# A change to a kernel

A Trainium2 kernel in Tile. Each change is traced through the code before it is run; then its result is given, and at the end why.

## The inputs

From the reference program:

~~~python
kernel_name = 'mk_flamingo_gated_d2_seqx_r4_0fbf85'
~~~

The reference program's inputs, by name, type and shape:

~~~text
x: float32 [4, 512, 256]
ctx_1024: float32 [4, 512, 256]
g_xattn: float32 [2]
g_ffn: float32 [2]
L0_xattn_Wq: float32 [256, 256]
L0_xattn_bq: float32 [256]
L0_xattn_Wk: float32 [256, 256]
L0_xattn_bk: float32 [256]
L0_xattn_Wv: float32 [256, 256]
L0_xattn_bv: float32 [256]
L0_xattn_Wo: float32 [256, 256]
L0_xattn_bo: float32 [256]
L0_ffn_W1: float32 [1024, 256]
L0_ffn_b1: float32 [1024]
L0_ffn_W2: float32 [256, 1024]
L0_ffn_b2: float32 [256]
L1_xattn_Wq: float32 [256, 256]
L1_xattn_Wk: float32 [256, 256]
L1_xattn_Wv: float32 [256, 256]
L1_ffn_W_router: float32 [256, 4]
L1_ffn_W1: float32 [4, 256, 1024]
L1_ffn_b1: float32 [4, 1024]
L1_ffn_Wo: float32 [1024, 256]
L1_ffn_bo: float32 [256]
L1_ffn_ln_gamma: float32 [256]
L1_ffn_ln_beta: float32 [256]
~~~

## The kernel

This version passes the check below. Parts that the changes do not touch are left out, as marked.

~~~python
from contextlib import ExitStack
import numpy as np
import concourse.bass as bass
import concourse.tile as tile
from concourse import mybir
from concourse.bass import ts
# ... lines 7 to 12 stand in the diff
PSUM = bass.MemoryType.PSUM
ET = mybir.EngineType
P = 128
B, S, D = 4, 512, 256
H, DK = 16, 16
NT = S // P
NC = D // P
HG = 4
HP = 32
VW = DK + 1
FF, NF = 1024, 8
# ... lines 24 to 29 stand in the diff
def flamingo_kernel(ctx: ExitStack, tc: tile.TileContext, t: dict, out: bass.AP):
    nc = tc.nc
    ctx.enter_context(
# ... lines 33 to 39 stand in the diff
    def bank_psum(name):
        return ps.tile([P, 512], F32, tag="bank", name=name)
    x = [const.tile([P, NT, D], F32, tag=f"x{b}", name=f"x{b}") for b in range(B)]
    cT = [const.tile([P, NC, S], F32, tag=f"cT{b}", name=f"cT{b}") for b in range(B)]
    def load_batch(b):
        nc.sync.dma_start(out=x[b], in_=t["x"][b].rearrange("(n p) d -> p n d", p=P))
        nc.scalar.dma_start(out=cT[b], in_=t["ctxT"][b].rearrange("(c p) s -> p c s", p=P))
    def load_attn(layer):
        got = []
        for src in ("wq", "wk", "wv"):
            w = const.tile([P, NC, D], F32, tag=f"{src}{layer}", name=f"{src}{layer}")
            nc.sync.dma_start(out=w, in_=t[f"{src}{layer}"].rearrange("(c p) f -> p c f", p=P))
            got.append(w)
        return got
    load_batch(0)
    attn_w = [load_attn(0)]
    qkb = const.tile([P, 2, NC], F32, tag="qkb", name="qkb")
    nc.scalar.dma_start(out=qkb, in_=t["qkb"].rearrange("r p t -> p r t"))
    half = const.tile([P, 2], F32, tag="half", name="half")
    nc.scalar.dma_start(out=half, in_=t["half"])
    ext = const.tile([P, 2, 2, NT], F32, tag="ext", name="ext")
    nc.scalar.dma_start(out=ext, in_=t["ext"])
    rows = const.tile([P, 6, D], F32, tag="rows", name="rows")
    nc.scalar.dma_start(out=rows, in_=t["rows"].partition_broadcast(P))
    bv0, bo0, b20, bo1, gam1, bet1 = (rows[:, i, :] for i in range(6))
    gates = const.tile([P, 4], F32, tag="gates", name="gates")
    nc.scalar.dma_start(out=gates, in_=t["gates"].partition_broadcast(P))
    wo0 = const.tile([P, NC, D], F32, tag="wo0", name="wo0")
    nc.scalar.dma_start(out=wo0, in_=t["wo0"].rearrange("(c p) f -> p c f", p=P))
    b10 = const.tile([P, NF], F32, tag="b10", name="b10")
# ... lines 70 to 96 stand in the diff
    tg = const.tile([P, 4], F32, tag="tg", name="tg")
    nc.scalar.activation(tg, gates, AF.Tanh)
    gx0, gx1, gf0, gf1 = (tg[:, i : i + 1] for i in range(4))
    dec = const.tile([P, P], F32, tag="dec", name="dec")
    nc.gpsimd.iota(
        dec, pattern=[[1, P]], base=0, channel_multiplier=-1, allow_small_or_imprecise_dtypes=True
    )
    nc.scalar.activation(dec, dec, AF.Abs)
    nc.scalar.activation(dec, dec, AF.Exp, scale=-DECAY)
    for row, g in ((bo0, gx0), (b20, gf0), (gam1, gf1), (bet1, gf1)):
        nc.vector.tensor_scalar_mul(row, row, g)
    att = tc.tile_pool(name="att", bufs=2)
    act = att.__enter__()
    kpos = act.tile([P, S], F32, tag="p", name="kpos", bufs=5)
    nc.gpsimd.iota(
        kpos, pattern=[[1, S]], base=0, channel_multiplier=0, allow_small_or_imprecise_dtypes=True
    )
    bqk = const.tile([P, 2, NC, 2], F32, tag="bqk", name="bqk")
    for i in range(2):
        for e in range(2):
            nc.vector.tensor_scalar_mul(bqk[:, i, :, e], qkb[:, i, :], half[:, e : e + 1])
    kext = []
    for tt in range(NC):
        kext.append([])
        for e in range(2):
            kx = act.tile([P, S], F32, tag=f"kx{tt}{e}", name=f"kx{tt}{e}", bufs=1)
            beta = sml.tile([P, NT], F32, tag="beta", name=f"beta{tt}{e}")
            nc.vector.tensor_scalar(beta, ext[:, e, 1, :], bqk[:, 1, tt, e : e + 1], None, ALU.add)
            for kt in range(NT):
                nc.vector.tensor_scalar(
                    kx[:, ts(kt, P)], kpos[:, ts(kt, P)], ext[:, e, 0, kt : kt + 1],
                    beta[:, kt : kt + 1], ALU.mult, ALU.add,
                )
            kext[tt].append(kx)
    kone = const.tile([P, 2], F32, tag="kone", name="kone")
    nc.gpsimd.memset(kone, 1.0)
    nc.vector.tensor_tensor(kone, kone, half, ALU.subtract)
    VC = H * VW + HP - VW
    v_sb = []
    for i in range(2):
        v = act.tile([P, NT, VC + 1], F32, tag=f"v{i}", name=f"v{i}", bufs=1)
        nc.gpsimd.memset(v, 0.0)
        vh = v[:, :, 0 : H * VW].rearrange("p n (h w) -> p n h w", w=VW)
        for n in range(NT):
            nc.gpsimd.memset(vh[:, n, :, DK : DK + 1], 1.0)
        v_sb.append((v, vh))
    tok = sml.tile([P, NT], F32, tag="tokpos", name="tokpos", bufs=1)
    nc.gpsimd.iota(
        tok, pattern=[[-P, NT]], base=0, channel_multiplier=-1, allow_small_or_imprecise_dtypes=True
    )
    m_sb = []
    for layer in range(2):
        m_sb.append([])
        for e in range(2):
            m = act.tile([P, NT, HG, HP], F32, tag=f"m{layer}{e}", name=f"m{layer}{e}", bufs=1)
            nc.gpsimd.memset(m, 0.0)
            if layer == 0:
                for n in range(NT):
                    r = SPARE[e] + 1 + n
                    nc.gpsimd.memset(m[:, n, :, r : r + 1], -1.0)
                    nc.vector.tensor_copy(
                        m[:, n, :, r + NT : r + NT + 1],
                        tok[:, n : n + 1].unsqueeze(1).to_broadcast([P, HG, 1]),
                    )
            m_sb[layer].append(m)
    def quantize(flat, name):
        thr = sml.tile([P, 2], F32, tag="qthr", name=f"qthr_{name}")
        part = sml.tile([P, 1], F32, tag="qpart", name=f"qpart_{name}")
        def total():
            nc.vector.tensor_reduce(part, flat, AX.X, ALU.add, apply_absolute_value=True)
        def limits():
            tot = bank_psum(f"qtot_{name}")
            nc.tensor.matmul(tot[:, 0:1], lhsT=ones, rhs=part, start=True, stop=True)
            mean = sml.tile([P, 1], F32, tag="qmean", name=f"qmean_{name}")
            nc.vector.tensor_scalar(mean, tot[:, 0:1], 1.0 / (D * FF), 1e-5, ALU.mult, ALU.add)
            nc.vector.tensor_scalar(thr[:, 0:1], mean, 0.5, None, ALU.mult)
            nc.vector.tensor_scalar(thr[:, 1:2], mean, -0.5, None, ALU.mult)
# ... lines 174 to 199 stand in the diff
            )
    def transposed(src, dst, c, name):
        pt = bank_psum(f"pt_{name}{c}")
        for n in range(NT):
            nc.tensor.transpose(pt[:, ts(n, P)], src[:, n, ts(c, P)], ident)
        nc.scalar.copy(dst[:, c, :], pt)
    def residual(b, n2, aT, chunks, w, g, name):
        py = []
        def half_of(i):
            def run():
                if i == 0:
                    py.append(bank_psum(f"py_{name}{n2}").rearrange("p (i d) -> p i d", i=2))
                n = 2 * n2 + i
                for c in range(chunks):
                    nc.tensor.matmul(
                        py[0][:, i, :], lhsT=aT[:, c, ts(n, P)], rhs=w[:, c, :],
                        start=(c == 0), stop=(c == chunks - 1),
                    )
                if i == 1:
                    xs = x[b][:, 2 * n2 : 2 * n2 + 2, :]
                    nc.vector.scalar_tensor_tensor(xs, py[0], g, xs, ALU.mult, ALU.add)
            return run
        return [half_of(0), half_of(1)]
    groups = [(layer, b, g // 2, g % 2) for layer in range(2) for b in range(B) for g in range(4)]
    xTs, qs, ks, q2s, pos, os_ = {}, {}, {}, {}, {}, {}
    ps_exp = {}
    def prepare(layer, b):
        nm = f"a{layer}_{b}"
        st = {}
        def norm():
            st["xn"] = act.tile([P, NT, D], F32, tag="xn", name=f"xn_{nm}", bufs=2)
            layernorm(x[b], st["xn"], 1e-5, nm)
        def turn(c):
            def run():
                if c == 0:
                    xTs[layer, b] = act.tile([P, NC, S], F32, tag="xT", name=f"xT_{nm}", bufs=3)
                transposed(st["xn"], xTs[layer, b], c, nm)
            return run
        def values(n2):
            def run():
                wv = attn_w[layer][2]
                vh = v_sb[b % 2][1]
                pv = bank_psum(f"pv{nm}{n2}").rearrange("p (i d) -> p i d", i=2)
                for i in range(2):
                    n = 2 * n2 + i
                    for c in range(NC):
                        nc.tensor.matmul(
                            pv[:, i, :], lhsT=cT[b][:, c, ts(n, P)], rhs=wv[:, c, :],
                            start=(c == 0), stop=(c == NC - 1),
                        )
                for i in range(2):
                    to = vh[:, 2 * n2 + i, :, 0:DK]
                    of = pv[:, i, :].rearrange("p (h d) -> p h d", d=DK)
                    if layer == 0:
                        nc.vector.tensor_tensor(to, of, bv0.rearrange("p (h d) -> p h d", d=DK), ALU.add)
                    else:
                        nc.scalar.activation(to, of, AF.Relu)
            return run
        return [norm, turn(0), turn(1), values(0), values(1)]
    def project(layer, b, tt):
        nm = f"{layer}_{b}{tt}"
        wq, wk, _ = attn_w[layer]
        def product(w, src, name):
            pp = bank_psum(f"{name}{nm}")
            for c in range(NC):
                nc.tensor.matmul(
                    pp, lhsT=w[:, c, ts(tt, P)], rhs=src[:, c, :], start=(c == 0), stop=(c == NC - 1)
                )
            return pp
        def queries():
            pq = product(wq, xTs[layer, b], "pq")
            for e in range(2):
                q = act.tile([P, S], F32, tag="q", name=f"q{nm}{e}", bufs=4)
                if layer == 0:
                    nc.scalar.activation(
                        q, pq, AF.Identity, bias=bqk[:, 0, tt, e : e + 1], scale=half[:, e : e + 1]
# ... lines 276 to 279 left out
        def keys():
            pk = product(wk, cT[b], "pk")
            for e in range(2):
                k = act.tile([P, S], F32, tag="k", name=f"k{nm}{e}", bufs=5)
                if layer == 0:
                    nc.vector.scalar_tensor_tensor(
                        k, pk, half[:, e : e + 1], kext[tt][e], ALU.mult, ALU.add
                    )
                else:
                    nc.scalar.activation(
                        k, pk, AF.Relu, bias=kone[:, e : e + 1], scale=half[:, e : e + 1]
# ... lines 291 to 293 left out
    def score(out_, lhs, rhs, i, n):
        r = slice(i * HP, (i + 1) * HP)
        nc.tensor.matmul(out_, lhsT=lhs[r, ts(n, P)], rhs=rhs[r, :], start=True, stop=True)
    def maxima(v, i):
        g = groups[v // NT]
        n = v % NT
        pm = bank_psum(f"pm{v}{i}")
        score(pm, qs[g], ks[g], i, n)
        m = m_sb[g[0]][g[3]]
        nc.vector.tensor_reduce(m[:, n, i, SPARE[g[3]] : SPARE[g[3]] + 1], pm, AX.X, ALU.max)
    def shift(s):
        g = groups[s]
        m = m_sb[g[0]][g[3]]
        pm = bank_psum(f"pmT{s}")
        for n in range(NT):
            nc.tensor.transpose(pm[:, ts(n, P)], m[:, n].rearrange("p h w -> p (h w)"), ident)
        q2 = act.tile([P, S], F32, tag="q2", name=f"q2_{s}", bufs=2)
        nc.vector.tensor_tensor(q2, qs[g], pm, ALU.subtract)
        q2s[g] = q2
    def weights(u, pair):
        g = groups[u // NT]
        kt = u % NT
        p = act.tile([P, 2, S], F32, tag="p", name=f"p{u}{pair}", bufs=5)
        banks = []
        for i in range(2):
            psc = bank_psum(f"psc{u}{pair}{i}")
# ... lines 320 to 323 left out
        if g[0] == 0:
            d = p[:, :, ts(kt, P)]
            nc.gpsimd.tensor_tensor(d, d, dec.unsqueeze(1).to_broadcast([P, 2, P]), ALU.mult)
        ps_exp[u, pair] = p
    def weighted(u):
        layer, b, tt, e = groups[u // NT]
        kt = u % NT
        if kt == 0:
            pos[u // NT] = pso.tile([P, S], F32, tag="po", name=f"po{u // NT}")
# ... lines 333 to 339 left out
    def finish(s):
        layer, b, tt, e = groups[s]
        st = {}
        def keep():
            st["oT"] = act.tile([P, S], F32, tag="oT", name=f"oT{s}", bufs=2)
            nc.scalar.copy(st["oT"], pos[s])
        def divide():
            pn = bank_psum(f"pn{s}")
            for n in range(NT):
                nc.tensor.transpose(pn[:, ts(n, P)], st["oT"][:, ts(n, P)], ident)
            pn = pn.rearrange("p (n h w) -> p n h w", h=HG, w=HP)
            rec = sml.tile([P, NT, HG], F32, tag="rec", name=f"rec{s}")
            nc.vector.reciprocal(rec, pn[:, :, :, DK])
            if layer == 1:
                nc.vector.tensor_scalar_mul(rec, rec, gx1)
            if (tt, e) == (0, 0):
                os_[layer, b] = act.tile([P, NT, D], F32, tag="o", name=f"o{layer}_{b}", bufs=2)
            ov = os_[layer, b].rearrange("p n (t i e d) -> p n t i e d", t=NC, i=HG, e=2)
            nc.vector.tensor_tensor(
                ov[:, :, tt, :, e, :], pn[:, :, :, 0:DK],
                rec.unsqueeze(3).to_broadcast([P, NT, HG, DK]), ALU.mult,
            )
            if layer == 1 and (tt, e) == (1, 1):
                nc.gpsimd.tensor_tensor(x[b], x[b], os_[layer, b], ALU.add)
        return keep, divide
    def ffn0(b):
        st = {}
        def turn_o(c):
            def run():
                if c == 0:
                    st["oT"] = act.tile([P, NC, S], F32, tag="xT", name=f"oTT{b}", bufs=3)
                    nc.gpsimd.tensor_tensor(
                        x[b], x[b], bo0.unsqueeze(1).to_broadcast([P, NT, D]), ALU.add
                    )
                transposed(os_[0, b], st["oT"], c, f"o{b}")
            return run
        def late(k, n2, *args):
            def run():
                if (args[-1], n2) not in st:
                    st[args[-1], n2] = residual(b, n2, st[args[0]], *args[1:])
                st[args[-1], n2][k]()
            return run
        def norm():
            st["xn"] = act.tile([P, NT, D], F32, tag="xn", name=f"xn_f0_{b}", bufs=2)
            layernorm(x[b], st["xn"], 1e-5, f"f0_{b}")
            nc.gpsimd.tensor_tensor(
                x[b], x[b], b20.unsqueeze(1).to_broadcast([P, NT, D]), ALU.add
            )
        def turn(c):
            def run():
                if c == 0:
                    st["xT"] = act.tile([P, NC, S], F32, tag="xT", name=f"xTf0_{b}", bufs=3)
                transposed(st["xn"], st["xT"], c, f"f0_{b}")
            return run
        def hidden(f):
            def run():
                if f == 0:
                    st["h"] = act.tile([P, NF, S], F32, tag="h", name=f"h{b}", bufs=1)
                ph = bank_psum(f"ph{b}{f}")
                for c in range(NC):
                    nc.tensor.matmul(
                        ph, lhsT=w1q[:, c, ts(f, P)], rhs=st["xT"][:, c, :],
                        start=(c == 0), stop=(c == NC - 1),
                    )
                nc.scalar.activation(st["h"][:, f, :], ph, AF.Relu, bias=b10[:, f : f + 1])
            return run
        nothing = lambda: None
        return [
            turn_o(0), turn_o(1),
            *(late(k, n2, "oT", NC, wo0, gx0, f"wo{b}") for n2 in range(2) for k in range(2)),
            norm, nothing, nothing, nothing,
            turn(0), turn(1),
# ... lines 412 to 417 stand in the diff
        for k, job in enumerate(jobs):
            at = int(2 * (first + (k + 0.5) * (last - first) / len(jobs)))
            places.setdefault((at // 2, at % 2), []).append(job)
    for s in range(len(groups)):
        places.setdefault((NT * s - 1, 0), []).append(lambda s=s: shift(s))
        keep, divide = finish(s)
        places.setdefault((NT * s + NT, 0), []).append(keep)
        places.setdefault((NT * s + NT + 1, 0), []).append(divide)
    for layer in range(2):
        for b in range(B):
            first = 4 * NT * (B * layer + b)
            if first:
                norm, *rest = prepare(layer, b)
                place([norm], first - 15, first - 14)
# ... lines 432 to 441 stand in the diff
        v = u + AHEAD
        for pair in range(2):
            if v < n_units:
                maxima(v, 2 * pair)
                maxima(v, 2 * pair + 1)
            if 0 <= u < n_units:
                weights(u, 1 - pair)
            if pair == 0 and 1 <= u <= n_units:
                weighted(u - 1)
# ... lines 451 to 554 stand in the diff
        o[:, SPARE[e], e, 1, :] = 1.0
        for n in range(NT):
            for kt in range(NT):
                o[:, SPARE[e] + 1 + n, e, 0, kt] = DECAY / SCALE * np.sign(n - kt)
                o[:, SPARE[e] + 1 + NT + n, e, 1, kt] = -DECAY / SCALE * np.sign(n - kt)
    return o.reshape(P, 2, 2, NT)
def _halves():
    o = np.zeros((HG, 2, DK, 2), np.float32)
    for e in range(2):
        o[:, e, :, e] = 1.0
    return o.reshape(P, 2)
def kernel(**inputs):
    import concourse.bacc as _bacc
    from concourse.bass_utils import run_bass_kernel_spmd as _run
    i = {name: np.asarray(v) for name, v in inputs.items()}
    a = {
        "x": i["x"],
        "ctxT": i["ctx_1024"].transpose(0, 2, 1),
        "wq0": i["L0_xattn_Wq"].T,
        "wk0": i["L0_xattn_Wk"].T,
        "wv0": i["L0_xattn_Wv"].T,
        "wo0": i["L0_xattn_Wo"].T,
        "wq1": i["L1_xattn_Wq"].T,
        "wk1": i["L1_xattn_Wk"].T,
        "wv1": i["L1_xattn_Wv"].T,
        "qkb": np.stack(
            [i["L0_xattn_bq"].reshape(NC, P).T, i["L0_xattn_bk"].reshape(NC, P).T]
        ),
        "half": _halves(),
        "ext": _extra_rows(),
        "rows": np.stack(
            [
                i["L0_xattn_bv"], i["L0_xattn_bo"], i["L0_ffn_b2"],
                i["L1_ffn_bo"], i["L1_ffn_ln_gamma"], i["L1_ffn_ln_beta"],
            ]
        ),
        "gates": np.concatenate([i["g_xattn"], i["g_ffn"]]),
        "w10": i["L0_ffn_W1"].T,
# ... lines 593 to 600 stand in the diff
    arrays, aps = {}, {}
    for name, v in a.items():
        arrays[f"in_{name}_dram"] = np.ascontiguousarray(v)
        aps[name] = nc.dram_tensor(f"in_{name}_dram", v.shape, F32, kind="ExternalInput").ap()
    out = nc.dram_tensor("out_dram", (B, S, D), F32, kind="ExternalOutput").ap()
    with tile.TileContext(nc) as tc:
        flamingo_kernel(tc, aps, out)
    r = _run(nc, [arrays], core_ids=[0])
    return r.results[0]["out_dram"]
~~~

## The check

Each version is built for the chip and then run in the instruction-level simulator with its race detector on. The run must end, and the outputs must be finite and agree with the reference within bounds. A version can fail by a data race, a semaphore race, a deadlock, NaN or inf, wrong values, a read of memory that it has not written, or a refusal by the build. The simulator fills memory that was never written with NaN and refuses most reads of bytes that still belong to an earlier tile. Tile gives a tile its slot at its first write; tiles of one tag take their slots in the order in which the code first writes them, while other ready work may be reordered; a deadlock over slots is found when the kernel is built.

## Change 1, to the kernel above

~~~diff
--- before.py
+++ after.py
@@ -7,6 +7,7 @@
 from concourse.masks import make_identity
 from concourse._compat import with_exitstack
 F32 = mybir.dt.float32
+U32 = mybir.dt.uint32
 AF = mybir.ActivationFunctionType
 ALU = mybir.AluOpType
 AX = mybir.AxisListType
@@ -24,6 +25,9 @@
 NE = 4
 SCALE = 1.0 / np.sqrt(DK)
 DECAY = 0.1
+TT = B * NT
+T_FULL = 9
+T_ALL = TT + NE - 1
 AHEAD = 5
 SPARE = (DK, 0)
 @with_exitstack
@@ -33,7 +37,8 @@
         tc.manual_schedule(engines={ET.PE, ET.DVE, ET.Activation, ET.Pool})
     )
     const = ctx.enter_context(tc.tile_pool(name="const", bufs=1))
-    wts = ctx.enter_context(tc.tile_pool(name="wts", bufs=1))
+    wts = ctx.enter_context(tc.tile_pool(name="wts", bufs=3))
+    dram = ctx.enter_context(tc.tile_pool(name="dram", bufs=1, space=bass.MemoryType.DRAM))
     sml = ctx.enter_context(tc.tile_pool(name="sml", bufs=4))
     ps = ctx.enter_context(tc.tile_pool(name="ps", bufs=7, space=PSUM))
     pso = ctx.enter_context(tc.tile_pool(name="pso", bufs=1, space=PSUM))
@@ -70,27 +75,39 @@
     nc.scalar.dma_start(out=b10, in_=t["b10"])
     for b in range(1, B):
         load_batch(b)
-    wff = wts.tile([P, 4 * FF], F32, tag="wff", name="wff")
-    w1q = wff[:, 0 : 2 * FF].rearrange("p (c f) -> p c f", c=NC)
-    w2q = wff[:, 2 * FF : 4 * FF].rearrange("p (c f) -> p c f", c=NF)
+    def weight_place(name):
+        return wts.tile([P, NC * FF + NF], F32, tag="wff", name=name)
+    w1f, w2f = (weight_place(name)[:, 0 : NC * FF] for name in ("w1q", "w2q"))
+    w1q = w1f.rearrange("p (c f) -> p c f", c=NC)
+    w2q = w2f.rearrange("p (c f) -> p c f", c=NF)
     nc.sync.dma_start(out=w1q, in_=t["w10"].rearrange("(c p) f -> p c f", p=P))
     nc.sync.dma_start(out=w2q, in_=t["w20"].rearrange("(c p) f -> p c f", p=P))
     attn_w.append(load_attn(1))
     wr = const.tile([P, NC, NE], F32, tag="wr", name="wr")
     nc.scalar.dma_start(out=wr, in_=t["wr"].rearrange("(c p) e -> p c e", p=P))
-    b1e = const.tile([NE, FF], F32, tag="b1e", name="b1e")
-    nc.scalar.dma_start(out=b1e, in_=t["b1e"])
-    wo1 = const.tile([P, NF, D], F32, tag="wo1", name="wo1")
-    nc.sync.dma_start(out=wo1, in_=t["wo1"].rearrange("(c p) f -> p c f", p=P))
     ident = const.tile([P, P], F32, tag="ident", name="ident")
     make_identity(nc, ident)
     ones = const.tile([P, P], F32, tag="ones", name="ones")
     nc.gpsimd.memset(ones, 1.0)
     power = const.tile([P, NT], F32, tag="power", name="power")
     nc.gpsimd.memset(power, -0.5)
-    pick = const.tile([NE, NE, P], F32, tag="pick", name="pick")
-    for e in range(NE):
-        nc.vector.tensor_copy(pick[:, e, :], ident[:NE, e : e + 1].to_broadcast([NE, P]))
+    before = const.tile([P, P], F32, tag="before", name="before")
+    nc.gpsimd.memset(before, 1.0)
+    nc.gpsimd.affine_select(
+        before, before, pattern=[[1, P]], base=-1, channel_multiplier=-1,
+        compare_op=ALU.is_ge, fill=0.0,
+    )
+    def counting(shape, pattern, base, up, name):
+        c = const.tile([P, *shape], F32, tag=name, name=name)
+        nc.gpsimd.iota(
+            c, pattern=pattern, base=base, channel_multiplier=up,
+            allow_small_or_imprecise_dtypes=True,
+        )
+        return c
+    from_one = counting([P], [[1, P]], 1, 0, "from_one")
+    tiles_of = counting([TT], [[P, TT]], 0, 0, "tiles_of")
+    token = counting([TT], [[P, TT]], 1, 1, "token")
+    part = counting([1], [[0, 1]], 0, 1, "part")
     order = const.tile([P, NT, NE], F32, tag="order", name="order")
     for e in range(NE):
         nc.gpsimd.memset(order[:, :, e : e + 1], float(NE - e))
@@ -174,26 +191,30 @@
         def piece(i):
             def run():
                 w = flat[:, ts(i, 512)]
-                neg = act.tile([P, 512], F32, tag="neg", name=f"neg_{name}{i}", bufs=1)
+                neg = act.tile([P, 512], F32, tag="oT", name=f"neg_{name}{i}", bufs=2)
                 nc.vector.tensor_scalar(neg, w, thr[:, 1:2], None, ALU.is_lt)
                 nc.vector.scalar_tensor_tensor(w, w, thr[:, 0:1], neg, ALU.is_gt, ALU.subtract)
             return run
         return [total, limits, *(piece(i) for i in range(4))]
-    def layernorm(src, dst, eps, name):
-        mv = sml.tile([P, NT, 2], F32, tag="mv", name=f"mv_{name}")
-        for n in range(NT):
+    def moments(src, eps, name):
+        k = src.shape[1]
+        mv = sml.tile([P, NT, 2], F32, tag="mv", name=f"mv_{name}")[:, 0:k, :]
+        for n in range(k):
             st = sml.tile([P, 6], F32, tag="st", name=f"st_{name}{n}")
             nc.vector.bn_stats(st, src[:, n, :])
             nc.vector.bn_aggr(mv[:, n, :], st)
-        var = sml.tile([P, NT], F32, tag="var", name=f"var_{name}")
+        var = sml.tile([P, NT], F32, tag="var", name=f"var_{name}")[:, 0:k]
         nc.gpsimd.tensor_scalar(var, mv[:, :, 1], eps, None, ALU.add)
-        rstd = sml.tile([P, NT], F32, tag="rstd", name=f"rstd_{name}")
-        nc.gpsimd.tensor_tensor(rstd, var, power, ALU.pow)
-        fix = sml.tile([P, NT], F32, tag="fix", name=f"fix_{name}")
+        rstd = sml.tile([P, NT], F32, tag="rstd", name=f"rstd_{name}")[:, 0:k]
+        nc.gpsimd.tensor_tensor(rstd, var, power[:, 0:k], ALU.pow)
+        fix = sml.tile([P, NT], F32, tag="fix", name=f"fix_{name}")[:, 0:k]
         nc.gpsimd.tensor_tensor(fix, rstd, rstd, ALU.mult)
         nc.gpsimd.tensor_tensor(fix, fix, var, ALU.mult)
         nc.gpsimd.tensor_scalar(fix, fix, -0.5, 1.5, ALU.mult, ALU.add)
         nc.gpsimd.tensor_tensor(rstd, rstd, fix, ALU.mult)
+        return mv, rstd
+    def layernorm(src, dst, eps, name):
+        mv, rstd = moments(src, eps, name)
         for n in range(NT):
             nc.gpsimd.tensor_scalar(
                 dst[:, n, :], src[:, n, :], mv[:, n, 0:1], rstd[:, n : n + 1], ALU.subtract, ALU.mult
@@ -412,6 +433,176 @@
             *(hidden(f) for f in range(NF)),
             *(late(k, n2, "h", NF, w2q, gf0, f"f0{b}") for n2 in range(2) for k in range(2)),
         ]
+    rows_d = dram.tile([B * S, 2 * D], F32, tag="rows_d", name="rows_d")
+    onehot = const.tile([P, TT, NE], F32, tag="onehot", name="onehot")
+    rank = const.tile([P, TT, NE], F32, tag="rank", name="rank")
+    count = const.tile([P, TT + 1, NE], F32, tag="count", name="count")
+    nc.gpsimd.memset(count[:, 0, :], 0.0)
+    taken = const.tile([P, NE], F32, tag="taken", name="taken")
+    get = const.tile([P, T_ALL], U32, tag="get", name="get")
+    put = const.tile([P, T_ALL], U32, tag="put", name="put")
+    wrow = const.tile([P, T_ALL], U32, tag="wrow", name="wrow")
+    def route(b):
+        st = {}
+        def norm():
+            st["xn"] = act.tile([P, NT, D], F32, tag="xn", name=f"xn_f1_{b}", bufs=2)
+            layernorm(x[b], st["xn"], 1e-5, f"f1_{b}")
+            nc.gpsimd.tensor_tensor(
+                x[b], x[b], bet1.unsqueeze(1).to_broadcast([P, NT, D]), ALU.add
+            )
+            rd = rows_d[b * S : (b + 1) * S, :].rearrange("(n p) d -> p n d", p=P)
+            nc.sync.dma_start(out=rd[:, :, 0:D], in_=st["xn"])
+            nc.sync.dma_start(out=rd[:, :, D : 2 * D], in_=x[b])
+        def turn(c):
+            def run():
+                if c == 0:
+                    st["xT"] = act.tile([P, NC, S], F32, tag="xT", name=f"xTf1_{b}", bufs=3)
+                transposed(st["xn"], st["xT"], c, f"f1_{b}")
+            return run
+        def logits():
+            plg = bank_psum(f"plg{b}")[:, 0 : NT * NE].rearrange("p (n e) -> p n e", e=NE)
+            for n in range(NT):
+                for c in range(NC):
+                    nc.tensor.matmul(
+                        plg[:, n, :], lhsT=st["xT"][:, c, ts(n, P)], rhs=wr[:, c, :],
+                        start=(c == 0), stop=(c == NC - 1),
+                    )
+            top = sml.tile([P, NT], F32, tag="top", name=f"top{b}")
+            nc.vector.tensor_reduce(top, plg, AX.X, ALU.max)
+            oh = onehot[:, ts(b, NT), :]
+            nc.vector.tensor_tensor(oh, plg, top.unsqueeze(2).to_broadcast([P, NT, NE]), ALU.is_ge)
+            nc.vector.tensor_tensor(oh, oh, order, ALU.mult)
+            nc.vector.tensor_reduce(top, oh, AX.X, ALU.max)
+            nc.vector.tensor_tensor(oh, oh, top.unsqueeze(2).to_broadcast([P, NT, NE]), ALU.is_equal)
+        def ranks():
+            prk = bank_psum(f"prk{b}")[:, 0 : 2 * NT * NE].rearrange(
+                "p (i n e) -> p i n e", i=2, e=NE
+            )
+            oh = onehot[:, ts(b, NT), :]
+            for i, m in enumerate((before, ones)):
+                nc.tensor.matmul(prk[:, i], lhsT=m, rhs=oh, start=True, stop=True)
+            for n in range(NT):
+                k = b * NT + n
+                nc.vector.tensor_tensor(count[:, k + 1, :], count[:, k, :], prk[:, 1, n, :], ALU.add)
+            nc.vector.tensor_tensor(
+                rank[:, ts(b, NT), :], prk[:, 0], count[:, b * NT : (b + 1) * NT, :], ALU.add
+            )
+        return [norm, turn(0), turn(1), logits, ranks]
+    def dispatch(second):
+        tiles = (TT, T_ALL - T_FULL) if second else ((B - 1) * NT, T_FULL)
+        K, T = tiles
+        j0 = T_FULL if second else 0
+        nm = f"d{int(second)}"
+        st = {}
+        def small(shape, tag):
+            return sml.tile([P, *shape], F32, tag=f"d_{tag}", name=f"{tag}_{nm}", bufs=1)
+        def across(v, *shape):
+            return v.to_broadcast([P, *shape])
+        def lists():
+            left = small([NE], "left")
+            if second:
+                nc.vector.tensor_tensor(left, count[:, K, :], taken, ALU.subtract)
+            else:
+                nc.vector.tensor_scalar(left, count[:, K, :], float(1 - P), None, ALU.add)
+            more = small([NE, TT], "more")
+            nc.vector.tensor_tensor(
+                more, across(left.unsqueeze(2), NE, TT), across(tiles_of.unsqueeze(1), NE, TT), ALU.is_gt
+            )
+            n_of = small([NE], "n_of")
+            nc.vector.tensor_reduce(n_of, more, AX.X, ALU.add)
+            ends = small([NE + 1], "ends")
+            nc.vector.memset(ends[:, 0:1], 0.0)
+            nc.vector.tensor_scalar(n_of, n_of, float(P), None, ALU.mult)
+            for e in range(NE):
+                nc.vector.tensor_tensor(
+                    ends[:, e + 1 : e + 2], ends[:, e : e + 1], n_of[:, e : e + 1], ALU.add
+                )
+            if not second:
+                nc.vector.tensor_scalar(ends, ends, float(P * T), None, ALU.min)
+                nc.vector.tensor_tensor(taken, ends[:, 1 : NE + 1], ends[:, 0:NE], ALU.subtract)
+            first = small([NE], "first")
+            if second:
+                nc.vector.tensor_tensor(first, ends[:, 0:NE], taken, ALU.subtract)
+            else:
+                nc.vector.tensor_copy(first, ends[:, 0:NE])
+            at = small([TT, NE], "at")[:, 0:K, :]
+            nc.vector.tensor_tensor(at, rank[:, 0:K, :], across(first.unsqueeze(1), K, NE), ALU.add)
+            ok = small([TT, NE], "ok")[:, 0:K, :]
+            if second:
+                nc.vector.tensor_tensor(
+                    ok, at, across(ends[:, 0:NE].unsqueeze(1), K, NE), ALU.is_ge
+                )
+            else:
+                nc.vector.tensor_tensor(
+                    ok, at, across(ends[:, 1 : NE + 1].unsqueeze(1), K, NE), ALU.is_lt
+                )
+            nc.vector.tensor_tensor(ok, ok, onehot[:, 0:K, :], ALU.mult)
+            nc.vector.scalar_tensor_tensor(at, at, 1.0, ok, ALU.add, ALU.mult)
+            place1 = small([TT], "place1")[:, 0:K]
+            nc.vector.tensor_reduce(place1, at, AX.X, ALU.add)
+            ge = small([TT, T_ALL - T_FULL + 1], "ge")[:, 0:K, 0 : T + 1]
+            nc.vector.tensor_tensor(
+                ge, across(place1.unsqueeze(2), K, T + 1),
+                across(tiles_of[:, 0 : T + 1].unsqueeze(1), K, T + 1), ALU.is_gt,
+            )
+            tid = small([TT, T_ALL - T_FULL], "tid")[:, 0:K, 0:T]
+            nc.vector.tensor_tensor(tid, ge[:, :, 0:T], ge[:, :, 1 : T + 1], ALU.subtract)
+            nc.vector.tensor_tensor(tid, tid, across(token[:, 0:K].unsqueeze(2), K, T), ALU.mult)
+            row1 = small([TT], "row1")[:, 0:K]
+            nc.vector.tensor_reduce(row1, ge[:, :, 1 : T + 1], AX.X, ALU.add)
+            nc.vector.scalar_tensor_tensor(row1, row1, float(-P), place1, ALU.mult, ALU.add)
+            past = small([T_ALL - T_FULL, NE - 1], "past")[:, 0:T, :]
+            nc.vector.tensor_tensor(
+                past, across(tiles_of[:, 0:T].unsqueeze(2), T, NE - 1),
+                across(ends[:, 1:NE].unsqueeze(1), T, NE - 1), ALU.is_ge,
+            )
+            ex = small([T_ALL - T_FULL], "ex")[:, 0:T]
+            nc.vector.tensor_reduce(ex, past, AX.X, ALU.add)
+            nc.vector.tensor_scalar(
+                wrow[:, j0 : j0 + T], ex, float(P), part[:, 0:1], ALU.mult, ALU.add
+            )
+            st.update(tid=tid, row1=row1)
+        def gathered(k0, k1):
+            def run():
+                if k0 == 0:
+                    st["pid"] = bank_psum(f"pid_{nm}")[:, 0:T]
+                for k in range(k0, k1):
+                    sel = sml.tile([P, P], F32, tag="sel", name=f"sel_{nm}{k}", bufs=2)
+                    nc.vector.tensor_scalar(
+                        sel, from_one, st["row1"][:, k : k + 1], None, ALU.is_equal
+                    )
+                    nc.tensor.matmul(
+                        st["pid"], lhsT=sel, rhs=st["tid"][:, k, :],
+                        start=(k == 0), stop=(k == K - 1),
+                    )
+                if k1 == K:
+                    nc.vector.tensor_scalar(
+                        get[:, j0 : j0 + T], st["pid"], 1.0, -1.0, ALU.max, ALU.add
+                    )
+                    none = small([T_ALL - T_FULL], "none")[:, 0:T]
+                    nc.vector.tensor_scalar(
+                        none, st["pid"], 0.0, float(2 * B * S), ALU.is_equal, ALU.mult
+                    )
+                    nc.vector.scalar_tensor_tensor(
+                        put[:, j0 : j0 + T], st["pid"], -1.0, none, ALU.add, ALU.add
+                    )
+            return run
+        return [lists, *(gathered(k, k + 4) for k in range(0, K, 4))]
+    xg, wg = {}, {}
+    def fetch(j):
+        have = (B if j >= T_FULL else B - 1) * S
+        xg[j] = wts.tile([P, 2 * D], F32, tag="xg", name=f"xg{j}", bufs=3)
+        nc.gpsimd.indirect_dma_start(
+            out=xg[j], out_offset=None, in_=rows_d[0:have, :],
+            in_offset=bass.IndirectOffsetOnAxis(ap=get[:, j : j + 1], axis=0),
+            bounds_check=have - 1, oob_is_err=False,
+        )
+        wg[j] = weight_place(f"wg{j}")
+        nc.gpsimd.indirect_dma_start(
+            out=wg[j], out_offset=None, in_=t["w1e"],
+            in_offset=bass.IndirectOffsetOnAxis(ap=wrow[:, j : j + 1], axis=0),
+            bounds_check=NE * P - 1, oob_is_err=False,
+        )
     n_units = len(groups) * NT
     places: dict[tuple[int, int], list] = {}
     def place(jobs, first, last):
@@ -432,10 +623,16 @@
                 place(rest, first - 12, first - 9)
                 place(project(layer, b, 0), first - 8, first - 6)
             place(project(layer, b, 1), first, first + 2)
-    place(quantize(wff[:, 0 : 2 * FF], "w1"), 4, 10)
-    place(quantize(wff[:, 2 * FF : 4 * FF], "w2"), 10, 16)
+    place(quantize(w1f, "w1"), 4, 10)
+    place(quantize(w2f, "w2"), 10, 16)
     for b, (first, last) in enumerate(((18, 42), (42, 62), (62, 80), (80, 96))):
         place(ffn0(b), first, last)
+    for b in range(B - 1):
+        first = 4 * NT * (B + b + 1) + 2
+        norm, *rest = route(b)
+        place([norm], first, first + 1)
+        place(rest, first + 5, first + 8)
+    place(dispatch(False), n_units - 6, n_units - 2)
     for job in prepare(0, 0) + project(0, 0, 0):
         job()
     for u in range(-AHEAD, n_units + 2):
@@ -451,104 +648,73 @@
             for job in places.pop((u, pair), ()):
                 job()
     assert not places, sorted(places)
+    fetch(0)
+    fetch(1)
     att.__exit__(None, None, None)
     act = ctx.enter_context(tc.tile_pool(name="moe", bufs=2))
-    w1e = act.tile([P, NE, NC, FF], F32, tag="w1e", name="w1e", bufs=1)
-    for e in range(NE):
-        nc.sync.dma_start(out=w1e[:, e], in_=t["w1e"][e].rearrange("(c p) f -> p c f", p=P))
-    def route(b):
-        st = {}
-        def norm():
-            st["xn"] = act.tile([P, NT, D], F32, tag="xn", name=f"xn_f1_{b}")
-            layernorm(x[b], st["xn"], 1e-5, f"f1_{b}")
-            nc.gpsimd.tensor_tensor(
-                x[b], x[b], bet1.unsqueeze(1).to_broadcast([P, NT, D]), ALU.add
-            )
-        def turn(c):
-            def run():
-                if c == 0:
-                    st["xT"] = act.tile([P, NC, S], F32, tag="xT", name=f"xTf1_{b}")
-                transposed(st["xn"], st["xT"], c, f"f1_{b}")
-            return run
-        def logits():
-            plg = bank_psum(f"plg{b}")[:, 0 : NT * NE].rearrange("p (n e) -> p n e", e=NE)
-            for n in range(NT):
+    wo1 = act.tile([P, NF, D], F32, tag="wo1", name="wo1", bufs=1)
+    nc.sync.dma_start(out=wo1, in_=t["wo1"].rearrange("(c p) f -> p c f", p=P))
+    norm3, *rest3 = route(B - 1)
+    norm3()
+    xs, hs = {}, {}
+    def turn_tile(j):
+        pt = bank_psum(f"ptx{j}")[:, 0 : NC * P]
+        for c in range(NC):
+            nc.tensor.transpose(pt[:, ts(c, P)], xg[j][:, ts(c, P)], ident)
+        xs[j] = act.tile([P, NC, P], F32, tag="xs", name=f"xs{j}", bufs=2)
+        nc.vector.tensor_copy(xs[j], pt.rearrange("p (c n) -> p c n", c=NC))
+    def hidden_tile(j):
+        hs[j] = act.tile([P, NF, P], F32, tag="ha", name=f"ha{j}", bufs=2)
+        w = wg[j][:, 0 : NC * FF].rearrange("p (c f) -> p c f", c=NC)
+        for f2 in range(2):
+            ph = bank_psum(f"pg{j}{f2}").rearrange("p (f n) -> p f n", n=P)
+            for f in range(NF // 2):
                 for c in range(NC):
                     nc.tensor.matmul(
-                        plg[:, n, :], lhsT=st["xT"][:, c, ts(n, P)], rhs=wr[:, c, :],
+                        ph[:, f, :], lhsT=w[:, c, ts(f2 * NF // 2 + f, P)], rhs=xs[j][:, c, :],
                         start=(c == 0), stop=(c == NC - 1),
                     )
-            top = sml.tile([P, NT], F32, tag="top", name=f"top{b}")
-            nc.vector.tensor_reduce(top, plg, AX.X, ALU.max)
-            oh = sml.tile([P, NT, NE], F32, tag="oh", name=f"oh{b}")
-            nc.vector.tensor_tensor(oh, plg, top.unsqueeze(2).to_broadcast([P, NT, NE]), ALU.is_ge)
-            nc.vector.tensor_tensor(oh, oh, order, ALU.mult)
-            nc.vector.tensor_reduce(top, oh, AX.X, ALU.max)
-            nc.vector.tensor_tensor(oh, oh, top.unsqueeze(2).to_broadcast([P, NT, NE]), ALU.is_equal)
-            st["oh"] = oh
-        def turn_oh():
-            poh = bank_psum(f"poh{b}")
-            for n in range(NT):
-                nc.tensor.transpose(poh[:NE, ts(n, P)], st["oh"][:, n, :], ident)
-            st["ohT"] = sml.tile([NE, S], F32, tag="ohT", name=f"ohT{b}", bufs=2)
-            nc.scalar.copy(st["ohT"], poh[:NE, :])
-        def masked(e):
-            def run():
-                if e == 0:
-                    st["xm"] = act.tile([P, NE, NC, S], F32, tag="xm", name=f"xm{b}")
-                pe = bank_psum(f"pe{b}{e}")
-                nc.tensor.matmul(pe, lhsT=pick[:, e, :], rhs=st["ohT"], start=True, stop=True)
-                for c in range(NC):
-                    nc.vector.tensor_tensor(st["xm"][:, e, c, :], st["xT"][:, c, :], pe, ALU.mult)
-                if e == 0:
-                    nc.gpsimd.tensor_tensor(
-                        st["xn"], st["xn"], bo1.unsqueeze(1).to_broadcast([P, NT, D]), ALU.add
-                    )
-            return run
-        return st, [norm, turn(0), turn(1), logits, turn_oh, *(masked(e) for e in range(NE))]
-    def experts(b, st, meanwhile):
-        meanwhile = list(meanwhile)
-        def other():
-            if meanwhile:
-                meanwhile.pop(0)()
-        a = act.tile([P, NF, S], F32, tag="a", name=f"a{b}", bufs=1)
-        other()
+            for f in range(NF // 2):
+                fa = f2 * NF // 2 + f
+                nc.scalar.activation(
+                    hs[j][:, fa, :], ph[:, f, :], AF.Gelu,
+                    bias=wg[j][:, NC * FF + fa : NC * FF + fa + 1],
+                )
+    def output_tile(j):
+        y = act.tile([P, D], F32, tag="y", name=f"y{j}", bufs=2)
+        nc.gpsimd.tensor_tensor(y, xg[j][:, 0:D], bo1, ALU.add)
+        py = bank_psum(f"pyf1_{j}")[:, 0:D]
         for f in range(NF):
-            ph = bank_psum(f"pg{b}{f}")
-            for e in range(NE):
-                for c in range(NC):
-                    nc.tensor.matmul(
-                        ph, lhsT=w1e[:, e, c, ts(f, P)], rhs=st["xm"][:, e, c, :],
-                        start=(e == 0 and c == 0), stop=False,
-                    )
-            nc.tensor.matmul(ph, lhsT=b1e[:, ts(f, P)], rhs=st["ohT"], start=False, stop=True)
-            nc.scalar.activation(a[:, f, :], ph, AF.Gelu)
-            other()
-        y = act.tile([P, NT, D], F32, tag="y", name=f"y{b}")
-        for n2 in range(NT // 2):
-            py = bank_psum(f"pyf1_{b}{n2}").rearrange("p (i d) -> p i d", i=2)
-            for i in range(2):
-                n = 2 * n2 + i
-                for f in range(NF):
-                    nc.tensor.matmul(
-                        py[:, i, :], lhsT=a[:, f, ts(n, P)], rhs=wo1[:, f, :],
-                        start=(f == 0), stop=(f == NF - 1),
-                    )
-            sl = slice(2 * n2, 2 * n2 + 2)
-            nc.vector.tensor_tensor(y[:, sl, :], py, st["xn"][:, sl, :], ALU.add)
-            other()
-        layernorm(y, y, 1e-12, f"y{b}")
-        for n in range(NT):
-            nc.vector.tensor_tensor(y[:, n, :], y[:, n, :], gam1, ALU.mult)
-            nc.vector.tensor_tensor(y[:, n, :], y[:, n, :], x[b][:, n, :], ALU.add)
-            nc.sync.dma_start(out=out[b, ts(n, P), :], in_=y[:, n, :])
-    st, jobs = route(0)
-    for job in jobs:
-        job()
-    for b in range(B):
-        following = route(b + 1) if b + 1 < B else (None, [])
-        experts(b, st, following[1])
-        st = following[0]
+            nc.tensor.matmul(
+                py, lhsT=hs[j][:, f, :], rhs=wo1[:, f, :], start=(f == 0), stop=(f == NF - 1)
+            )
+        nc.vector.tensor_tensor(y, y, py, ALU.add)
+        mv, rstd = moments(y.unsqueeze(1), 1e-12, f"y{j}")
+        nc.vector.tensor_scalar(y, y, mv[:, 0, 0:1], rstd[:, 0:1], ALU.subtract, ALU.mult)
+        nc.vector.tensor_tensor(y, y, gam1, ALU.mult)
+        nc.vector.tensor_tensor(y, y, xg[j][:, D : 2 * D], ALU.add)
+        nc.gpsimd.indirect_dma_start(
+            out=out.rearrange("b s d -> (b s) d"),
+            out_offset=bass.IndirectOffsetOnAxis(ap=put[:, j : j + 1], axis=0),
+            in_=y, in_offset=None, bounds_check=B * S - 1, oob_is_err=False,
+        )
+    later = [*rest3, *dispatch(True)]
+    turn_tile(0)
+    for j in range(T_ALL + 1):
+        if j + 2 < T_ALL:
+            if j + 2 == T_FULL:
+                while later:
+                    later.pop(0)()
+            fetch(j + 2)
+        if j + 1 < T_ALL:
+            turn_tile(j + 1)
+        if j < T_ALL:
+            hidden_tile(j)
+        if j > 0:
+            output_tile(j - 1)
+        for _ in range(2):
+            if later and j > 0:
+                later.pop(0)()
 def _extra_rows():
     o = np.zeros((HG, HP, 2, 2, NT), np.float32)
     for e in range(2):
@@ -593,8 +759,13 @@
         "b10": i["L0_ffn_b1"].reshape(NF, P).T,
         "w20": i["L0_ffn_W2"].T,
         "wr": i["L1_ffn_W_router"],
-        "w1e": i["L1_ffn_W1"],
-        "b1e": i["L1_ffn_b1"],
+        "w1e": np.concatenate(
+            [
+                i["L1_ffn_W1"].reshape(NE, NC, P, FF).transpose(0, 2, 1, 3).reshape(NE * P, NC * FF),
+                i["L1_ffn_b1"].reshape(NE, NF, P).transpose(0, 2, 1).reshape(NE * P, NF),
+            ],
+            axis=1,
+        ),
         "wo1": i["L1_ffn_Wo"],
     }
     nc = _bacc.Bacc("TRN2", target_bir_lowering=False, num_devices=1)
~~~

### Trace

1. Hunks in order.
- `U32` added.
- `TT`=16, `T_FULL`=9, `T_ALL`=19.
- `wts` goes to `bufs=3`; new DRAM pool `dram`.
- Tag "wff" becomes [P, 2056] fp32 with three slots (`w1q`, `w2q`, later `wg`); `b1e`, `wo1`, `pick` leave `const`; `before`, `from_one`, `tiles_of`, `token`, `part` enter.
- `neg` moves to tag "oT", `bufs=2`; `moments` is split out of `layernorm`.
- New `rows_d`, `onehot`, `rank`, `count`, `taken`, `get`, `put`, `wrow`; `route`, `dispatch`, `fetch` (tag "xg", `bufs=3`, in `wts`).
- `route(0..2)` and `dispatch(False)` are placed in the attention loop.
- The expert stage becomes 19 gathered tiles with tags "xs", "ha", "y" and an indirect scatter to `out`.
- Host `w1e` becomes [512, 2056].

2. Does `route(b)` run after the layer-1 add into `x[b]`? `n_units` = 128. For b=0, `first` = 16·5+2 = 82, so `norm` gets `at` = int(2·82.5) = 165, place (82,1). The last group of layer 1, batch 0 is s=19, and its `divide` stands at (81,0). For b=2: `norm` at (114,1), `divide` at (113,0). `rest` for b=2 ends with `ranks` at int(2·(119+3.5·0.75)) = 243, place (121,1). `dispatch(False)` has four jobs: (122,1), (123,1), (124,1), (125,1). The add precedes the norm and `ranks` precedes `lists`.

3. Is the routing arithmetic right? `before[p, j]` keeps 1 where j−p−1 ≥ 0, so `prk[:, 0]` counts earlier tokens of the tile; `ones` gives the tile totals. Both matmuls use `start=True, stop=True` on disjoint columns, and data survives the clearing of bits. Take `count[:, 12]` = 400 for each expert as a hand case: `left` = 273 exceeds 0, 128, 256, so 3 tiles, 384 ≤ 400: full tiles only. `ends` = 0, 384, 768, 1152, 1536, clamped to 1152; `taken` = 384, 384, 384, 0. With 1536 tokens there are at least 9 full tiles, since the four remainders total at most 508. The second round has 2048−1152 = 896 tokens in at most 7+3 = 10 tiles, and `T_ALL - T_FULL` = 10. `ge` needs 11 columns of `tiles_of`, which has 16. Empty places give `get` = 0 and `put` = 4095, beyond `bounds_check` 2047. The counts fit.

4. Does `neg` on tag "oT" block? It is [P, 512] fp32 like `oT{s}`, with the same `bufs`. Each `neg` is written and read within `piece`; `oT{s}` lives from `keep` at (4s+4,0) to `divide` at (4s+5,0). At most two are open, and every reader is written earlier in the code than the tile that takes its slot.

5. Do the moved "xn" and "xT" tiles fit? `xn_f1_0` is written at (82,1) and last read by `turn(1)` near unit 88. `xn_f0_3` of `ffn0(3)` and `xn_a1_2` fall near the same units. The placement lines of `prepare` give `norm` for (1,2) at first−15 = 81, place (81,1), and its turns at places (84,0) and (84,1). `ffn0(3)` spreads 24 jobs over 80–96, and `norm` is job 6: `at` = int(2·(80+6.5·16/24)) = 168, place (84,0). This needs the slot of `xn_a1_2`, whose last reader is `turn(1)`. With four jobs over 84–87 the turns lie at int(2·84.375) = 168, place (84,0), and int(2·85.125) = 170, place (85,0).

6. That corrects step 5: `turn(1)` of (1,2) is at (85,0), not (84,1). The job count of `ffn0` is 2+4+4+2+8+4 = 24, so `xn_f0_3` at (84,0) stands. The order of first writes on "xn" (`bufs=2`) is `xn_a1_2` (81,1), `xn_f1_0` (82,1), `xn_f0_3` (84,0). The third needs a free slot. `xn_a1_2` is freed only after the PE transposes of (85,0); `xn_f1_0` only after its turns, at int(2·(87+0.375)) = 174, place (87,0), and (88,0).

7. Does that close a cycle? The writer of `xn_f0_3` is `nc.gpsimd.tensor_scalar(dst[:, n, :], ...)` in `layernorm`, on Pool, at (84,0). The kernel enters `tc.manual_schedule` for PE, DVE, Activation and Pool; the name points to code order. Pool then stands until PE has passed (85,0). PE work before that: besides the placed `turn(0)` and `divide`, the `maxima`, `weights`, `weighted` of the trips u=84 and u=85, on units from 83 to 90. These are layer-1 units (64 and up), so the Pool line under `if g[0] == 0` in `weights` is not issued. No other job between (84,0) and (85,0) needs Pool: the next `ffn0` jobs are `nothing`, and `divide` for s=20 at (85,0) uses Pool only for (1,1). `turn(1)` reads `xn_a1_2`, written earlier on Pool. PE gets there and Pool resumes: a stall, no cycle.

8. Do the "wff" slots turn? Order: `w1q`, `w2q`, `wg0`, `wg1`, `wg2`. `wg1` and `wg2` reuse slots last read by `ffn0(3)` before unit 96. `fetch(j + 2)` needs `wg[j-1]`, last read by `hidden_tile(j-1)` one trip earlier. Closed by code order.

9. Do the "xg" slots turn? Before the loop `xg0` and `xg1` are open. Trip j=0: `fetch(2)` takes the third slot; `turn_tile(1)`, `hidden_tile(0)`; no `output_tile`. Trip j=1: `fetch(3)` writes `xg3` and needs a slot. `xg0` is still to be read by `output_tile(0)`, which the code writes later in the same trip: `nc.gpsimd.tensor_tensor(y, xg[j][:, 0:D], bo1, ALU.add)` and the final `nc.vector.tensor_tensor(y, y, xg[j][:, D : 2 * D], ALU.add)`. `xg1` and `xg2` have readers in later trips. Four tiles are live against `bufs=3`.

10. Is it a cycle? The writer is `nc.gpsimd.indirect_dma_start(out=xg[j], ...)`, issued from Pool, ahead of the Pool add that reads `xg0`. The Trainium skill, "DMA: Bandwidth & Descriptors", states that DMA engines do not wait on semaphores and that the wait happens on the issuing sequencer. With Pool held in code order, the gather waits for the release of `xg0`, which waits for an add behind it on Pool. Every trip from j=1 to j=16 repeats this: j=9 has `xg11` against `xg8`, j=16 has `xg18` against `xg15`. Unlike step 7, the freeing reader sits on the blocked engine. The cycle falls away only if the Pool DMA may be moved behind that add.

11. Remaining places. `fetch` reads `rows_d[0:have]`: 1536 rows for j<9, written by `route(0..2)`; 2048 rows from j=9, after `norm3()`. `later` is drained at j=7 before `fetch(9)` reads `get[:, 9]`. `pid_d1` stays open across trips while other banks are taken from seven slots, each freed by earlier code. New Pool operands are all in SBUF or DRAM; `get`, `put`, `wrow` are written by DVE, each with at most one PSUM input. The SBUF total is not formed here; a refusal for space is possible.

12. Weighing. The arithmetic and the other tags close. The fourth "xg" tile at `fetch(3)` waits for a reader that stands behind it on Pool, and this would be found when the kernel is built, before any race or value. A space refusal ranks below it, and a pass needs the scheduler to move the gather despite the manual schedule. The forecast is a deadlock over the "xg" slots.

Verdict before the run: it deadlocks (chance of passing: 22 in 100).

### Result

The version deadlocked.

~~~text
DeadlockException: Deadlock detected!
Tile xg3_6433 (needed by I-6436, InstDMACopy from kernel.py::595) is waiting for a slot of tag 'xg' of pool 'wts' (bufs=3); all of that tag's slots are held by xg0_6336, xg1_6344, xg2_6393.
If the tiles on a line above must be live at the same time, raise bufs= for their tag or give some of them another tag.
  line 777, in kernel: with tile.TileContext(nc) as tc:
~~~

## Trying a fix

Steps 9 and 10 found it: `xg3` is the gather of `fetch(3)`, and `xg0`, `xg1`, `xg2` hold all three slots. A repair must put `output_tile(j - 1)` before `fetch(j + 2)`; reordering takes no SBUF, unlike a fourth 2 KiB slot.

~~~diff
--- before.py
+++ after.py
@@ -702,4 +702,8 @@
     turn_tile(0)
     for j in range(T_ALL + 1):
+        if j + 1 < T_ALL:
+            turn_tile(j + 1)
+        if j > 0:
+            output_tile(j - 1)
         if j + 2 < T_ALL:
             if j + 2 == T_FULL:
@@ -707,10 +711,6 @@
                     later.pop(0)()
             fetch(j + 2)
-        if j + 1 < T_ALL:
-            turn_tile(j + 1)
         if j < T_ALL:
             hidden_tile(j)
-        if j > 0:
-            output_tile(j - 1)
         for _ in range(2):
             if later and j > 0:
~~~

Both Pool and DVE readers of `xg[j - 1]` now precede the gather that takes its slot, and `xg[j + 1]` is fetched one trip before `turn_tile(j + 1)`. The "wff", "xs", "ha" and "y" slots still turn with two or three buffers, and the nine `later` jobs end by j=5. No SBUF is added. A tight space total, or a race or wrong value in the indirect DMAs that the deadlock hid, remains the main risk. Chance of passing: 80 in 100.

The patched version passed the check.

The patched version passes, so the new order cures the fault; the check found no race or wrong value behind it. It was not run on a chip. "A repair must put `output_tile(j - 1)` before `fetch(j + 2)`" is too strong: `bufs=4` on "xg" would also close the cycle if it fits. In exchange, both gathers of a trip now stand on Pool behind `output_tile(j - 1)` and its scatter.

## Why change 1 failed

The check gives the first half of the rule, that a tile gets its slot at its first write, and the message shows who holds the slots; the slot is free only after the last access, read or write, of the tile that held it, here a read. With Pool in `tc.manual_schedule`, a reader written behind the waiting gather on Pool did not free it. Before the change the expert weights sat in the one tile `w1e`, with no ring of gathered tiles.

On a chip. The build stops while the instructions are being ordered, so no program exists and nothing reaches a chip.

The trace in hindsight. Steps 9 and 10 decided it. Step 5's "(84,0) and (84,1)" was false: the turns lie at (84,0) and (85,0), as step 6 corrected. Step 3's hand case cannot occur, since four counts of 400 make 1600 and the first round holds 1536 tokens; its bounds of 9 and 10 tiles do not rest on it. Step 11's "drained at j=7" is too late: `later` holds nine jobs, popped two a trip from j=1, and is empty after trip j=5. Steps 7 and 10 guessed the meaning of `tc.manual_schedule` from its name. The result settles step 10's doubt: the gather was not moved behind the add. The patched version keeps "xn" at `bufs=2`, so step 7's stall was no cycle. It also keeps every tile's size and every `bufs`, so its pass settles the space doubt of steps 11 and 12: the tiles fit.

To carry over. When a loop fetches tiles ahead and consumes them behind, count the tiles of the tag that are live at the fetch, up to the last access, read or write, in code order, and compare with `bufs`. A count above `bufs` is a deadlock only where the reader that would free a slot stands, directly or through what it waits for, behind the write that waits; the third "xn" tile of step 7 waited for a reader on PE that could still run. Here, under `tc.manual_schedule`, a reader written later on the engine that issues the fetch did not free the slot.
